# A change to a kernel

A Trainium2 kernel in Tile. Each change is traced through the code before it is run; then its result is given, and at the end why.

## The kernel

This version passes the check below.

~~~python
import math
from contextlib import ExitStack
import numpy as np
import concourse.bass as bass
import concourse.tile as tile
from concourse import mybir
from concourse.masks import make_identity
from concourse._compat import with_exitstack
F32 = mybir.dt.float32
AF = mybir.ActivationFunctionType
ALU = mybir.AluOpType
AX = mybir.AxisListType
PSUM = bass.MemoryType.PSUM
P = 128
EPS = 1e-5
NUM_HEADS = 16
HEAD_DIM = 32
N_GROUP = 4
TOPK_GROUP = 2
TOP_K = 2
def rope_table(seq_len, dim):
    pos = np.arange(seq_len, dtype=np.float32)[:, None]
    div = np.exp(np.arange(0, dim, 2, dtype=np.float32) * np.float32(-math.log(10000.0) / dim))
    angle = (pos * div.astype(np.float32)).astype(np.float64)
    pe = np.zeros((seq_len, dim), dtype=np.float32)
    pe[:, 0::2] = np.sin(angle)
    pe[:, 1::2] = np.cos(angle)
    return np.ascontiguousarray(pe.T)
@with_exitstack
def sandwich_kernel(
    ctx: ExitStack,
    tc: tile.TileContext,
    x: bass.AP,
    w_dkv: bass.AP,
    b_dkv: bass.AP,
    w_dq: bass.AP,
    b_dq: bass.AP,
    w_uk: bass.AP,
    b_uk: bass.AP,
    w_uv: bass.AP,
    b_uv: bass.AP,
    w_uq: bass.AP,
    b_uq: bass.AP,
    w_kr: bass.AP,
    b_kr: bass.AP,
    w_qr: bass.AP,
    b_qr: bass.AP,
    w_o: bass.AP,
    b_o: bass.AP,
    w_router_t: bass.AP,
    e_bias: bass.AP,
    w_up: bass.AP,
    w_down: bass.AP,
    shared_up: bass.AP,
    shared_down: bass.AP,
    pe_t: bass.AP,
    out: bass.AP,
):
    nc = tc.nc
    B, S, D = x.shape
    NE, _, INTER = w_up.shape
    HID = shared_up.shape[1]
    NT = S // P
    NK = D // P
    NI = INTER // P
    NH = HID // P
    NGRP = NUM_HEADS // 4
    SCALE = 1.0 / math.sqrt(HEAD_DIM)
    GSZ = NE // N_GROUP
    HALF = S // 2
    T = B * S
    I32 = mybir.dt.int32
    const = ctx.enter_context(tc.tile_pool(name="const", bufs=1))
    small = ctx.enter_context(tc.tile_pool(name="small", bufs=4))
    sh = ctx.enter_context(tc.tile_pool(name="sh", bufs=1))
    ps_s = ctx.enter_context(tc.tile_pool(name="ps_s", bufs=2, space=PSUM))
    ps_o = ctx.enter_context(tc.tile_pool(name="ps_o", bufs=4, space=PSUM))
    dram = ctx.enter_context(tc.tile_pool(name="dram", bufs=1, space=bass.MemoryType.DRAM))
    until_tail = ExitStack()
    sb = until_tail.enter_context(tc.tile_pool(name="sb", bufs=1))
    until_routed = ExitStack()
    at = until_routed.enter_context(tc.tile_pool(name="at", bufs=1))
    REGION = T + P
    NTILES = (TOP_K * T) // P + NE - 1
    table = dram.tile([NE * REGION + P, D], F32, name="table")
    y_rows = dram.tile([NTILES * P, D], F32, name="y_rows")
    x_rows = dram.tile([T, D], F32, name="x_rows")
    s_rows = dram.tile([T, D], F32, name="s_rows")
    def load_rows(src, b, name):
        t = sh.tile([P, NT, D], F32, tag="x", name=f"{name}_{b}", bufs=2)
        for i in range(NT):
            nc.sync.dma_start(t[:, i, :], src[b, i * P : (i + 1) * P, :])
        return t
    xs, res = {0: load_rows(x, 0, "x")}, {}
    none = sh.tile([P, D], F32, tag="ysh", name="none", bufs=2)
    nc.vector.memset(none, 0.0)
    nc.sync.dma_start(table[NE * REGION :, :], none)
    ident = const.tile([P, P], F32, name="ident")
    make_identity(nc, ident)
    eps_t = const.tile([P, 1], F32, name="eps_t")
    nc.vector.memset(eps_t, EPS)
    def chunked(src, name):
        t = const.tile([P, src.shape[0] // P, src.shape[1]], F32, name=name)
        nc.sync.dma_start(t, src.rearrange("(c p) n -> p c n", p=P))
        return t
    def column(src, name):
        t = const.tile([P, 1], F32, name=name)
        nc.sync.dma_start(t, src.rearrange("(p o) -> p o", o=1))
        return t
    def on_all_partitions(src, name):
        n = src.shape[0]
        t = const.tile([P, n], F32, name=name)
        nc.sync.dma_start(t, src.partition_broadcast(P))
        return t
    def content_weights(w, b, name):
        wt = const.tile([P, D], F32, name=f"w_{name}")
        nc.sync.dma_start(wt, w)
        bt = const.tile([P, NGRP], F32, name=f"b_{name}")
        with nc.allow_non_contiguous_dma(reason="a bias of 2 KB, once"):
            nc.sync.dma_start(bt, b.rearrange("(m p) -> p m", p=P))
        return wt, bt
    def rope_weights(w, b, name):
        wt = const.tile([P, NK, HEAD_DIM], F32, name=f"w_{name}")
        nc.sync.dma_start(wt, w.rearrange("(c p) d -> p c d", p=P))
        bt = const.tile([P, 1], F32, name=f"b_{name}")
        for s in range(4):
            nc.sync.dma_start(
                bt[s * HEAD_DIM : (s + 1) * HEAD_DIM, :], b.rearrange("(p o) -> p o", o=1)
            )
        return wt, bt
    wdkv, bdkv = chunked(w_dkv, "wdkv"), column(b_dkv, "bdkv")
    wdq, bdq = chunked(w_dq, "wdq"), column(b_dq, "bdq")
    wkr, bkr = rope_weights(w_kr, b_kr, "kr")
    wqr, bqr = rope_weights(w_qr, b_qr, "qr")
    pe = const.tile([P, S], F32, name="pe")
    for s in range(4):
        nc.sync.dma_start(pe[s * HEAD_DIM : (s + 1) * HEAD_DIM, :], pe_t)
    wuk, buk = content_weights(w_uk, b_uk, "uk")
    wuq, buq = content_weights(w_uq, b_uq, "uq")
    for t in (wuq, buq, wqr, bqr):
        nc.vector.tensor_scalar(t, t, SCALE, None, ALU.mult)
    wuv = const.tile([P, D], F32, name="wuv")
    nc.sync.dma_start(wuv, w_uv)
    buv = const.tile([P, NK], F32, name="buv")
    with nc.allow_non_contiguous_dma(reason="a bias of 2 KB, once"):
        nc.sync.dma_start(buv, b_uv.rearrange("(m p) -> p m", p=P))
    wo = chunked(w_o, "wo")
    bo = on_all_partitions(b_o, "bo")
    wr = chunked(w_router_t, "wr")
    ebias = on_all_partitions(e_bias, "ebias")
    tri = const.tile([P, NE, NE], F32, name="tri")
    nc.vector.memset(tri, 0.0)
    for i in range(1, NE):
        nc.vector.memset(tri[:, i, 0:i], 1.0)
    wsd = chunked(shared_down, "wsd")
    slots = [const.tile([P, NT, TOP_K], I32, name=f"slots_{b}") for b in range(B)]
    which = const.tile([P, B * NT, TOP_K, NE], F32, name="which")
    place = const.tile([P, B * NT, TOP_K], F32, name="place")
    weight = const.tile([P, B * NT, TOP_K], F32, name="weight")
    back = const.tile([P, B * NT, TOP_K], I32, name="back")
    counts = [const.tile([P, NE], F32, name=f"counts_{i}") for i in range(B + 1)]
    ones = const.tile([P, P], F32, name="ones")
    nc.vector.memset(ones, 1.0)
    nc.vector.memset(counts[0], 0.0)
    earlier = const.tile([P, P], F32, name="earlier")
    nc.gpsimd.memset(earlier, 1.0)
    nc.gpsimd.affine_select(
        out=earlier, in_=earlier, pattern=[[1, P]], compare_op=ALU.is_gt, fill=0.0,
        base=0, channel_multiplier=-1,
    )
    eR = const.tile([P, NE], F32, name="eR")
    nc.gpsimd.iota(eR, pattern=[[REGION, NE]], base=0, channel_multiplier=0,
                   allow_small_or_imprecise_dtypes=True)
    def norm_stats(rows, name):
        n = len(rows)
        mv = small.tile([P, n, 2], F32, tag="mv", name=f"mv_{name}")
        for i, r in enumerate(rows):
            st = small.tile([P, 6], F32, tag="st", name=f"st_{name}_{i}")
            nc.vector.bn_stats(st, r)
            nc.vector.bn_aggr(mv[:, i, :], st)
        rstd = small.tile([P, n], F32, tag="rstd", name=f"rstd_{name}")
        nc.scalar.activation(rstd, mv[:, :, 1], AF.Sqrt, bias=eps_t)
        nc.vector.reciprocal(rstd, rstd)
        return mv, rstd
    def normalize(dst, src, mv, rstd, i):
        nc.vector.tensor_scalar(
            dst, src, mv[:, i, 0:1], rstd[:, i : i + 1], ALU.subtract, ALU.mult
        )
    def turn_rows(rows, dstT, i, name):
        pt = ps_o.tile([P, NK, P], F32, tag="o", name=f"pt_{name}_{i}")
        for k in range(NK):
            nc.tensor.transpose(pt[:, k, :], rows[:, i, k * P : (k + 1) * P], ident)
        nc.scalar.copy(dstT[:, :, i * P : (i + 1) * P], pt)
    xnT, lat, vs, kq = {}, {}, {}, {}
    def norm_x(b):
        mv, rstd = norm_stats([xs[b][:, i, :] for i in range(NT)], f"a{b}")
        for i in range(NT):
            normalize(xs[b][:, i, :], xs[b][:, i, :], mv, rstd, i)
    def turn_x(b, i):
        if i == 0:
            xnT[b] = sh.tile([P, NK, S], F32, tag="xT", name=f"xnT_{b}", bufs=2)
        turn_rows(xs[b], xnT[b], i, f"a{b}")
        if i == NT - 1:
            del xs[b]
    def project(b, what):
        w, bias = {"ckv": (wdkv, bdkv), "cq": (wdq, bdq)}[what]
        ps = ps_o.tile([P, S], F32, tag="o", name=f"ps_{what}_{b}")
        for k in range(NK):
            nc.tensor.matmul(
                ps, lhsT=w[:, k, :], rhs=xnT[b][:, k, :], start=(k == 0), stop=(k == NK - 1)
            )
        t = at.tile([P, S], F32, tag=what, name=f"{what}_{b}")
        nc.scalar.activation(t, ps, AF.Identity, bias=bias)
        lat[b, what] = t
    def project_rope(b):
        ps = ps_o.tile([P, S], F32, tag="o", name=f"ps_rope_{b}")
        for k in range(NK):
            for s, w in enumerate((wkr, wkr, wqr, wqr)):
                nc.tensor.matmul(
                    ps[s * HEAD_DIM : (s + 1) * HEAD_DIM, :],
                    lhsT=w[:, k, :],
                    rhs=xnT[b][:, k, :],
                    start=(k == 0),
                    stop=(k == NK - 1),
                )
        half = P // 2
        for i, (what, bias) in enumerate((("kr", bkr), ("qr", bqr))):
            r = slice(i * half, (i + 1) * half)
            t = at.tile([P, S], F32, tag=what, name=f"{what}_{b}")[0:half, :]
            nc.vector.scalar_tensor_tensor(t, ps[r, :], bias[r, :], pe[r, :], ALU.add, ALU.mult)
            lat[b, what] = t
    def rope_scores(b, a):
        tiles = []
        for qt in (2 * a, 2 * a + 1):
            ps = ps_o.tile([P, S], F32, tag="o", name=f"ps_rope_{b}_{qt}")
            r0 = qt % 2 * HEAD_DIM
            nc.tensor.matmul(
                ps,
                lhsT=lat[b, "qr"][r0 : r0 + HEAD_DIM, qt * P : (qt + 1) * P],
                rhs=lat[b, "kr"][r0 : r0 + HEAD_DIM, :],
                start=True,
                stop=True,
            )
            tiles.append(ps)
        for qt, ps in zip((2 * a, 2 * a + 1), tiles):
            rope[b, qt] = at.tile([P, S], F32, tag="rope", name=f"rope_{b}_{qt}", bufs=NT)
            nc.scalar.copy(rope[b, qt], ps)
    def values(b, i):
        if i == 0:
            vs[b] = at.tile([P, NT, D], F32, tag="v", name=f"v_{b}")
        ps = ps_o.tile([P, D], F32, tag="o", name=f"ps_v_{b}_{i}")
        nc.tensor.matmul(
            ps, lhsT=lat[b, "ckv"][:, i * P : (i + 1) * P], rhs=wuv, start=True, stop=True
        )
        nc.scalar.copy(vs[b][:, i, :], ps)
    def heads(b, m):
        got = []
        for w, bias, c, tag in (
            (wuk, buk, lat[b, "ckv"], "k"),
            (wuq, buq, lat[b, "cq"], "q"),
        ):
            ps = ps_o.tile([P, S], F32, tag="o", name=f"ps_{tag}_{b}_{m}")
            nc.tensor.matmul(ps, lhsT=w[:, m * P : (m + 1) * P], rhs=c, start=True, stop=True)
            t = at.tile([P, S], F32, tag=tag, name=f"{tag}_{b}_{m}", bufs=2)
            nc.scalar.activation(t, ps, AF.Identity, bias=bias[:, m : m + 1])
            got.append(t)
        kq[b, m] = got
    NSTEP = NGRP * NT
    rope, probs, pTs, ctxs = {}, {}, {}, {}
    def scores(b, g):
        m, qt = divmod(g, NT)
        k, q = kq[b, m]
        tiles = []
        for h in range(4):
            if h % 2 == 0:
                tiles.append(ps_s.tile([P, 2, S], F32, tag="s", name=f"s_{b}_{g}_{h // 2}"))
            r0 = h * HEAD_DIM
            nc.tensor.matmul(
                tiles[-1][:, h % 2, :],
                lhsT=q[r0 : r0 + HEAD_DIM, qt * P : (qt + 1) * P],
                rhs=k[r0 : r0 + HEAD_DIM, :],
                start=True,
                stop=True,
            )
        pr = at.tile([P, 4, S], F32, tag="p", name=f"p_{b}_{g}", bufs=2)
        nmax = small.tile([P, 4], F32, tag="nmax", name=f"nmax_{b}_{g}")
        den = small.tile([P, 4], F32, tag="den", name=f"den_{b}_{g}")
        for h in range(4):
            nc.vector.tensor_tensor_reduce(
                out=pr[:, h, :],
                in0=tiles[h // 2][:, h % 2, :],
                in1=rope[b, qt],
                scale=-1.0,
                scalar=3.0e38,
                op0=ALU.add,
                op1=ALU.min,
                accum_out=nmax[:, h : h + 1],
            )
            nc.scalar.activation(
                pr[:, h, :],
                pr[:, h, :],
                AF.Exp,
                bias=nmax[:, h : h + 1],
                scale=-1.0,
                accum_out=den[:, h : h + 1],
            )
        probs[b, g] = pr, den
    def keys_first(b, g, a):
        m, qt = divmod(g, NT)
        if qt == 0 and a == 0:
            pTs[b, m] = at.tile([P, 4, NT, S], F32, tag="pT", name=f"pT_{b}_{m}")
        pr, _ = probs[b, g]
        for h in (2 * a, 2 * a + 1):
            pt = ps_o.tile([P, NT, P], F32, tag="o", name=f"pt_{b}_{g}_{h}")
            for c in range(NT):
                nc.tensor.transpose(pt[:, c, :], pr[:, h, c * P : (c + 1) * P], ident)
            to = pTs[b, m][:, h, :, qt * P : (qt + 1) * P]
            if h % 2 == 0:
                nc.vector.tensor_copy(to, pt)
            else:
                nc.scalar.copy(to, pt)
        if a == 1:
            del probs[b, g]
    def divide(b, g):
        pr, den = probs[b, g]
        rden = small.tile([P, 4], F32, tag="rden", name=f"rden_{b}_{g}")
        nc.vector.reciprocal(rden, den)
        for h in range(4):
            nc.gpsimd.tensor_scalar(
                pr[:, h, :], pr[:, h, :], rden[:, h : h + 1], 1.0, ALU.mult, ALU.mult
            )
    def weighted_sum(b, m):
        ps = ps_o.tile([P, S], F32, tag="o", name=f"o_{b}_{m}")
        pT = pTs.pop((b, m))
        for c in range(NT):
            for h in range(4):
                r0 = h * HEAD_DIM
                col = (4 * m + h) * HEAD_DIM
                nc.tensor.matmul(
                    ps[r0 : r0 + HEAD_DIM, :],
                    lhsT=vs[b][:, c, col : col + HEAD_DIM],
                    rhs=pT[:, h, c, :],
                    start=(c == 0),
                    stop=(c == NT - 1),
                )
        ctxs[b, m] = at.tile([P, S], F32, tag="ctx", name=f"ctx_{b}_{m}", bufs=5)
        nc.scalar.activation(ctxs[b, m], ps, AF.Identity, bias=buv[:, m : m + 1])
    ao, xT, sc_, comb_, chosen_, slot_ = {}, {}, {}, {}, {}, {}
    def project_out(b, i):
        if i == 0:
            ao[b] = sb.tile([P, NT, D], F32, tag="ao", name=f"ao_{b}")
            res[b] = load_rows(x, b, "res")
        ps = ps_o.tile([P, D], F32, tag="o", name=f"ps_ao_{b}_{i}")
        for c in range(NK):
            nc.tensor.matmul(
                ps,
                lhsT=ctxs[b, c][:, i * P : (i + 1) * P],
                rhs=wo[:, c, :],
                start=(c == 0),
                stop=(c == NK - 1),
            )
        nc.vector.tensor_tensor(ao[b][:, i, :], ps, bo, ALU.add)
    def residual(b):
        rows = [ao[b][:, i, :] for i in range(NT)]
        mv, rstd = norm_stats(rows, f"o{b}")
        for i, r in enumerate(rows):
            normalize(r, r, mv, rstd, i)
            xb = res[b][:, i, :]
            nc.gpsimd.tensor_tensor(xb, xb, r, ALU.add)
            r0 = b * S + i * P
            nc.sync.dma_start(x_rows[r0 : r0 + P, :], xb)
    def norm_f(b):
        mv, rstd = norm_stats([res[b][:, i, :] for i in range(NT)], f"f{b}")
        for i in range(NT):
            normalize(ao[b][:, i, :], res[b][:, i, :], mv, rstd, i)
        del res[b]
    def turn_f(b, i):
        if i == 0:
            late = b == B - 1
            xT[b] = sh.tile(
                [P, NK, S], F32, tag="x" if late else "xT", name=f"xT_{b}", bufs=2
            )
        turn_rows(ao[b], xT[b], i, f"f{b}")
    def top(values, n, k, per, name):
        shape = [P, per, n, n]
        other = values.unsqueeze(2).to_broadcast(shape)
        this = values.unsqueeze(3).to_broadcast(shape)
        gt = sb.tile(shape, F32, tag=f"gt{n}", name=f"gt_{name}")
        nc.vector.tensor_tensor(gt, other, this, ALU.is_gt)
        eq = sb.tile(shape, F32, tag=f"eq{n}", name=f"eq_{name}")
        nc.vector.tensor_tensor(eq, other, this, ALU.is_equal)
        before = tri[:, 0:n, 0:n].unsqueeze(1).to_broadcast(shape)
        nc.vector.tensor_tensor(eq, eq, before, ALU.mult)
        nc.vector.tensor_tensor(gt, gt, eq, ALU.add)
        chosen = sb.tile([P, per, n], F32, tag=f"chosen{n}", name=f"chosen_{name}", bufs=2)
        nc.vector.tensor_reduce(chosen, gt, AX.X, ALU.add)
        nc.vector.tensor_scalar(chosen, chosen, float(k), None, ALU.is_lt)
        return chosen
    def logits(b):
        ps = ps_o.tile([P, S], F32, tag="o", name=f"ps_r_{b}")
        pr = ps[:, 0 : NT * NE].rearrange("p (t e) -> p t e", e=NE)
        for i in range(NT):
            for k in range(NK):
                nc.tensor.matmul(
                    pr[:, i, :],
                    lhsT=xT[b][:, k, i * P : (i + 1) * P],
                    rhs=wr[:, k, :],
                    start=(k == 0),
                    stop=(k == NK - 1),
                )
        sc = sb.tile([P, NT, NE], F32, tag="sc", name=f"sc_{b}")
        nc.scalar.activation(sc, pr, AF.Sigmoid)
        sc_[b] = sc
    def groups(b):
        sc = sc_[b]
        s = sb.tile([P, NT, NE], F32, tag="sm", name=f"s_{b}")
        nc.vector.tensor_tensor(s, sc, ebias.unsqueeze(1).to_broadcast([P, NT, NE]), ALU.add)
        assert GSZ == 4
        sg = s.rearrange("p t (g e) -> p (t g) e", e=GSZ)
        two = sb.tile([P, NT * N_GROUP, 6], F32, tag="two", name=f"two_{b}")
        nc.vector.tensor_tensor(two[:, :, 0:3], sg[:, :, 0:3], sg[:, :, 1:4], ALU.add)
        nc.vector.tensor_tensor(two[:, :, 3:5], sg[:, :, 0:2], sg[:, :, 2:4], ALU.add)
        nc.vector.tensor_tensor(two[:, :, 5:6], sg[:, :, 0:1], sg[:, :, 3:4], ALU.add)
        gs = sb.tile([P, NT, N_GROUP], F32, tag="gs", name=f"gs_{b}")
        nc.vector.tensor_reduce(gs.rearrange("p t g -> p (t g)"), two, AX.X, ALU.max)
        gm = top(gs, N_GROUP, TOPK_GROUP, NT, f"g_{b}")
        gmb = gm.rearrange("p t g -> p (t g)").unsqueeze(2).to_broadcast([P, NT * N_GROUP, GSZ])
        nc.vector.tensor_tensor(sg, sg, gmb, ALU.mult)
        chosen_[b] = (s, sb.tile([P, NT, NE], F32, tag="chosen", name=f"chosen_{b}"))
    def experts(b, a):
        s, chosen = chosen_[b]
        h = NT // 2
        got = top(s[:, a * h : (a + 1) * h, :], NE, TOP_K, h, f"e_{b}_{a}")
        nc.vector.tensor_copy(chosen[:, a * h : (a + 1) * h, :], got)
    def weights(b):
        chosen = chosen_[b][1]
        comb = sb.tile([P, NT, NE], F32, tag="comb", name=f"comb_{b}")
        nc.vector.tensor_tensor(comb, chosen, sc_[b], ALU.mult)
        total = sb.tile([P, NT], F32, tag="total", name=f"total_{b}")
        nc.vector.tensor_reduce(total, comb, AX.X, ALU.add)
        nc.vector.tensor_scalar(total, total, 1e-20, None, ALU.add)
        nc.vector.reciprocal(total, total)
        nc.vector.tensor_tensor(
            comb, comb, total.unsqueeze(2).to_broadcast([P, NT, NE]), ALU.mult
        )
        comb_[b] = comb
    def assign(b):
        chosen = chosen_[b][1]
        cum = sb.tile([P, NT + 1, NE], F32, tag="cum", name=f"cum_{b}")
        nc.vector.memset(cum[:, 0, :], 0.0)
        for i in range(NT):
            nc.vector.tensor_tensor(cum[:, i + 1, :], cum[:, i, :], chosen[:, i, :], ALU.add)
        ps = ps_o.tile([P, S], F32, tag="o", name=f"ps_pos_{b}")
        pos = ps[:, 0 : (NT + 1) * NE].rearrange("p (t e) -> p t e", e=NE)
        nc.tensor.matmul(pos, lhsT=ones, rhs=cum, start=True, stop=False)
        nc.tensor.matmul(pos[:, 0:NT, :], lhsT=earlier, rhs=chosen, start=False, stop=True)
        nc.vector.tensor_tensor(counts[b + 1], pos[:, NT, :], counts[b], ALU.add)
        base = sb.tile([P, NE], F32, tag="base", name=f"base_{b}")
        nc.vector.tensor_tensor(base, counts[b], eR, ALU.add)
        slot = sb.tile([P, NT, NE], F32, tag="slot", name=f"slot_{b}")
        nc.vector.tensor_tensor(
            slot, pos[:, 0:NT, :], base.unsqueeze(1).to_broadcast([P, NT, NE]), ALU.add
        )
        mine = sb.tile([P, NT, NE], F32, tag="mine", name=f"mine_{b}")
        nc.vector.tensor_tensor(mine, slot, chosen, ALU.mult)
        pl = place[:, b * NT : (b + 1) * NT, :]
        total = sb.tile([P, NT], F32, tag="stotal", name=f"stotal_{b}")
        nc.vector.tensor_reduce(total, mine, AX.X, ALU.add)
        nc.vector.tensor_reduce(pl[:, :, 1], mine, AX.X, ALU.max)
        nc.vector.tensor_tensor(pl[:, :, 0], total, pl[:, :, 1], ALU.subtract)
        nc.vector.tensor_copy(slots[b], pl)
        slot_[b] = slot
    def unordered(put):
        tc.declare_no_dep(put.ins, group="scatter", reason="the scatters write different rows")
        tc.add_to_no_dep_group("scatter", put.ins)
    def scatter(idx, src):
        unordered(
            nc.gpsimd.indirect_dma_start(
                out=table[:, :],
                out_offset=bass.IndirectOffsetOnAxis(ap=idx, axis=0),
                in_=src,
                in_offset=None,
            )
        )
    def send(b, i):
        for j in range(TOP_K):
            scatter(slots[b][:, i, j : j + 1], ao[b][:, i, :])
    def note(b):
        mine = sb.tile([P, NT, NE], F32, tag="mine", name=f"mine2_{b}")
        r = slice(b * NT, (b + 1) * NT)
        for j in range(TOP_K):
            wh = which[:, r, j, :]
            nc.vector.tensor_tensor(
                wh, slot_[b], place[:, r, j].unsqueeze(2).to_broadcast([P, NT, NE]), ALU.is_equal
            )
            nc.vector.tensor_tensor(mine, wh, comb_[b], ALU.mult)
            nc.vector.tensor_reduce(weight[:, r, j], mine, AX.X, ALU.add)
    hT, wsu_, ysum = {}, {}, {}
    def load_wsu(b, a, i):
        if (b, a, i) not in wsu_ and b < B:
            wsu = sh.tile([P, NK, INTER], F32, tag="wsu", name=f"wsu_{b}_{a}_{i}", bufs=2)
            cols = shared_up[:, i * P : i * P + INTER]
            nc.sync.dma_start(wsu, cols.rearrange("(c p) i -> p c i", p=P))
            wsu_[b, a, i] = wsu
    def shared_up_chunk(b, a, i, late):
        if i % NI == 0:
            load_wsu(b, a, i)
            load_wsu(b + (a and i + NI == NH), a ^ (i + NI == NH), (i + NI) % NH)
        if i == 0:
            hT[b] = sh.tile([P, NH, HALF], F32, tag="hT", name=f"hT_{b}_{a}")
        if late:
            ps = ps_s.tile([P, 2, S], F32, tag="s", name=f"h_{b}_{a}_{i}")[:, 0, :]
        else:
            ps = ps_o.tile([P, S], F32, tag="o", name=f"h_{b}_{a}_{i}")
        for k in range(NK):
            nc.tensor.matmul(
                ps[:, 0:HALF],
                lhsT=wsu_[b, a, i - i % NI][:, k, (i % NI) * P : (i % NI + 1) * P],
                rhs=xT[b][:, k, a * HALF : (a + 1) * HALF],
                start=(k == 0),
                stop=(k == NK - 1),
            )
        nc.scalar.activation(hT[b][:, i, :], ps[:, 0:HALF], AF.Relu)
        nc.vector.tensor_tensor(hT[b][:, i, :], hT[b][:, i, :], hT[b][:, i, :], ALU.mult)
    def shared_down_tile(b, a, t, half, finish):
        c = b * NT + 2 * a + t
        if half == 0:
            ysum[c] = ps_o.tile([P, D], F32, tag="o", name=f"y_{b}_{a}_{t}")
        for i in range(half * NH // 2, (half + 1) * NH // 2):
            nc.tensor.matmul(
                ysum[c],
                lhsT=hT[b][:, i, t * P : (t + 1) * P],
                rhs=wsd[:, i, :],
                start=(i == 0),
                stop=(i == NH - 1),
            )
        if half == 1:
            finish(ysum.pop(c), c)
    def store_shared(ps, c):
        y = sh.tile([P, D], F32, tag="ysh", name=f"ysh_{c}", bufs=2)
        nc.scalar.copy(y, ps)
        nc.sync.dma_start(s_rows[c * P : (c + 1) * P, :], y)
    UP, DOWN = 1.72, 3.43
    def shared_list(b, finish, late=False):
        got = []
        for a in range(2):
            got += [(UP, lambda a=a, i=i: shared_up_chunk(b, a, i, late)) for i in range(NH)]
            got += [
                (DOWN, lambda a=a, t=t, i=i: shared_down_tile(b, a, t, i, finish))
                for t in range(NT // 2)
                for i in range(2)
            ]
        return got
    def plan():
        n = counts[B]
        NQ = T // P
        steps = sb.tile([P, NTILES + 1], F32, tag="gs", name="steps")
        nc.gpsimd.iota(steps, pattern=[[1, NTILES + 1]], base=0, channel_multiplier=0,
                       allow_small_or_imprecise_dtypes=True)
        zeros = sh.tile([P, D], F32, tag="ysh", name="zeros", bufs=2)
        nc.vector.memset(zeros, 0.0)
        pads = sb.tile([P, NE], I32, tag="base", name="pads")
        nc.vector.tensor_tensor(pads, n, eR, ALU.add)
        for e in range(NE):
            queue = nc.sync if e % 2 else nc.scalar
            row = queue.value_load(pads[0:1, e : e + 1], min_val=0, max_val=NE * REGION - P)
            unordered(queue.dma_start(table[bass.ds(row, P), :], zeros))
        full = sb.tile([P, NE], F32, tag="stotal", name="full")
        nc.vector.tensor_scalar(full, n, 1.0 / P, None, ALU.mult)
        big = sb.tile([P, NE, NQ], F32, tag="gt16", name="big")
        nc.vector.tensor_tensor(
            big,
            full.unsqueeze(2).to_broadcast([P, NE, NQ]),
            steps[:, 0:NQ].unsqueeze(1).to_broadcast([P, NE, NQ]),
            ALU.is_gt,
        )
        tiles = sb.tile([P, NE], F32, tag="sc", name="tiles")
        nc.vector.tensor_reduce(tiles, big, AX.X, ALU.add)
        ends = sb.tile([P, NE, NE], F32, tag="eq16", name="ends")
        nc.vector.tensor_tensor(
            ends, tri[:, 0:NE, 0:NE], tiles.unsqueeze(1).to_broadcast([P, NE, NE]), ALU.mult
        )
        first = sb.tile([P, NE], F32, tag="sm", name="first")
        nc.vector.tensor_reduce(first, ends, AX.X, ALU.add)
        last = sb.tile([P, NE], F32, tag="chosen", name="last")
        nc.vector.tensor_tensor(last, first, tiles, ALU.add)
        shape = [P, NTILES, NE]
        at = steps[:, 0:NTILES].unsqueeze(2).to_broadcast(shape)
        cmp = sh.tile(shape, F32, tag="hT", name="cmp")
        expert = sb.tile([P, NTILES], F32, tag="cum", name="expert")
        nc.vector.tensor_tensor(cmp, at, last.unsqueeze(1).to_broadcast(shape), ALU.is_ge)
        nc.vector.tensor_reduce(expert, cmp, AX.X, ALU.add)
        begun = sb.tile([P, NTILES], F32, tag="slot", name="begun")
        nc.vector.tensor_tensor(cmp, at, first.unsqueeze(1).to_broadcast(shape), ALU.is_ge)
        nc.vector.tensor_tensor(cmp, cmp, first.unsqueeze(1).to_broadcast(shape), ALU.mult)
        nc.vector.tensor_reduce(begun, cmp, AX.X, ALU.max)
        row = sb.tile([P, NTILES], F32, tag="mine", name="row")
        nc.vector.tensor_tensor(row, steps[:, 0:NTILES], begun, ALU.subtract)
        used = sb.tile([P, NTILES], F32, tag="two", name="used")
        nc.vector.tensor_scalar(used, expert, float(NE), float(P), ALU.is_lt, ALU.mult)
        nc.vector.tensor_tensor(row, row, used, ALU.mult)
        nc.vector.tensor_scalar(used, expert, float(REGION), None, ALU.mult)
        lists = sb.tile([P, 3, NTILES], I32, tag="lists", name="lists")
        nc.vector.memset(lists[:, 2, 0:NBUF], 1)
        nc.vector.tensor_tensor(
            lists[:, 2, NBUF:], expert[:, NBUF:], expert[:, : NTILES - NBUF], ALU.not_equal
        )
        nc.vector.tensor_tensor(lists[:, 0, :], row, used, ALU.add)
        nc.vector.tensor_scalar(lists[:, 1, :], expert, float(NE - 1), None, ALU.min)
        shift = sb.tile([P, NE], F32, tag="comb", name="shift")
        nc.vector.scalar_tensor_tensor(shift, first, float(P), eR, ALU.mult, ALU.subtract)
        shape = [P, B * NT, TOP_K, NE]
        nc.vector.tensor_tensor(
            which, which, shift.unsqueeze(1).unsqueeze(1).to_broadcast(shape), ALU.mult
        )
        moved = sb.tile([P, B * NT, TOP_K], F32, tag="gt4", name="moved")
        nc.vector.tensor_reduce(moved, which, AX.X, ALU.add)
        nc.vector.tensor_tensor(back, moved, place, ALU.add)
        return lists
    NBUF = 3
    def routed(rt, lists):
        xg, xgT, hg = {}, {}, {}
        sets = []
        for i in range(NBUF):
            sets.append((
                rt.tile([P, NK, INTER], F32, name=f"set_up_{i}"),
                rt.tile([P, NI, D], F32, name=f"set_down_{i}"),
            ))
        def fetch_rows(j):
            row = nc.sync.value_load(lists[0:1, 0, j : j + 1], min_val=0, max_val=NE * REGION)
            xg[j] = rt.tile([P, D], F32, tag="xg", name=f"xg_{j}", bufs=4)
            nc.sync.dma_start(xg[j], table[bass.ds(row, P), :])
        def fetch_weights(j):
            e = nc.sync.value_load(lists[0:1, 1, j : j + 1], min_val=0, max_val=NE - 1)
            load = nc.sync.value_load(lists[0:1, 2, j : j + 1], min_val=0, max_val=1)
            wu, wd = sets[j % NBUF]
            nc.sync.dma_start(
                wu, w_up[bass.ds(e, 1)].rearrange("o (c p) i -> p (o c) i", p=P), cond=load
            )
            nc.sync.dma_start(
                wd, w_down[bass.ds(e, 1)].rearrange("o (c p) d -> p (o c) d", p=P), cond=load
            )
        def turn(j):
            pt = ps_o.tile([P, NK, P], F32, tag="o", name=f"pt_g_{j}")
            for k in range(NK):
                nc.tensor.transpose(pt[:, k, :], xg[j][:, k * P : (k + 1) * P], ident)
            xgT[j] = rt.tile([P, NK, P], F32, tag="xgT", name=f"xgT_{j}", bufs=4)
            nc.scalar.copy(xgT[j], pt)
        def up(j):
            ph = ps_s.tile([P, 2, S], F32, tag="s", name=f"hg_{j}")
            for i in range(NI):
                for k in range(NK):
                    nc.tensor.matmul(
                        ph[:, 0, i * P : (i + 1) * P],
                        lhsT=sets[j % NBUF][0][:, k, i * P : (i + 1) * P],
                        rhs=xgT[j][:, k, :],
                        start=(k == 0),
                        stop=(k == NK - 1),
                    )
            h = rt.tile([P, NI * P], F32, tag="hgT", name=f"hgT_{j}", bufs=4)
            nc.scalar.activation(h, ph[:, 0, 0 : NI * P], AF.Relu)
            nc.vector.tensor_tensor(h, h, h, ALU.mult)
            hg[j] = h
        def down(j):
            py = ps_o.tile([P, D], F32, tag="o", name=f"yg_{j}")
            for i in range(NI):
                nc.tensor.matmul(
                    py,
                    lhsT=hg[j][:, i * P : (i + 1) * P],
                    rhs=sets[j % NBUF][1][:, i, :],
                    start=(i == 0),
                    stop=(i == NI - 1),
                )
            y = sh.tile([P, D], F32, tag="ysh", name=f"ysb_{j}", bufs=2)
            nc.vector.tensor_copy(y, py)
            nc.scalar.dma_start(y_rows[j * P : (j + 1) * P, :], y)
        AHEAD = 3
        for j in range(AHEAD):
            fetch_rows(j)
        for j in range(NBUF - 1):
            fetch_weights(j)
        turn(0)
        for j in range(NTILES + 1):
            if j + 1 < NTILES:
                turn(j + 1)
            if j < NTILES:
                up(j)
            if j > 0:
                down(j - 1)
            if j + AHEAD < NTILES:
                fetch_rows(j + AHEAD)
            if j + NBUF - 1 < NTILES:
                fetch_weights(j + NBUF - 1)
    def prepare(c, with_shared):
        t = end.tile([P, 4, D], F32, tag="end", name=f"end_{c}", bufs=SLOTS)
        nc.sync.dma_start(t[:, 0, :], x_rows[c * P : (c + 1) * P, :])
        if with_shared:
            nc.sync.dma_start(t[:, 1, :], s_rows[c * P : (c + 1) * P, :])
        for j in range(TOP_K):
            nc.gpsimd.indirect_dma_start(
                out=t[:, 2 + j, :],
                out_offset=None,
                in_=y_rows[:, :],
                in_offset=bass.IndirectOffsetOnAxis(ap=back[:, c, j : j + 1], axis=0),
            )
        return t
    SLOTS, LEAD = 10, 6
    def complete(c, t, shared=None):
        acc = t[:, 1, :]
        nc.vector.scalar_tensor_tensor(
            acc, t[:, 2, :], weight[:, c, 0:1], acc if shared is None else shared,
            ALU.mult, ALU.add,
        )
        nc.vector.scalar_tensor_tensor(
            acc, t[:, 3, :], weight[:, c, 1:2], acc, ALU.mult, ALU.add
        )
        mv, rstd = norm_stats([acc], f"y{c}")
        off = small.tile([P, 1], F32, tag="off", name=f"off_{c}")
        nc.vector.scalar_tensor_tensor(
            off, mv[:, 0, 0:1], -1.0, rstd, ALU.mult, ALU.mult
        )
        nc.scalar.activation(acc, acc, AF.Identity, bias=off, scale=rstd)
        nc.gpsimd.tensor_tensor(acc, acc, t[:, 0, :], ALU.add)
        while stores:
            stores.pop()()
        b, i = divmod(c, NT)
        stores.append(lambda: nc.sync.dma_start(out[b, i * P : (i + 1) * P, :], acc))
    stores = []
    LATE = 2
    BUDGET = 6.4
    BRIDGE = 7.0
    MM = 0.858
    waiting = []
    def beside(b, g):
        now, e, n = [], b - 1, b + 1
        add = lambda cost, f, *args: now.append((cost, lambda: f(*args)))
        if e >= 0:
            if g in (2, 3):
                for i in (2 * g - 4, 2 * g - 3):
                    add(4 * MM, project_out, e, i)
            if g == 4:
                add(0, residual, e)
            if g == 5:
                add(0, norm_f, e)
            if g == 6:
                for i in range(NT):
                    add(0.44, turn_f, e, i)
            if g == 7:
                add(3.5, logits, e)
                add(0, groups, e)
            if g in (8, 9):
                add(0, experts, e, g - 8)
            if g == 9:
                add(0, weights, e)
            if g == 10:
                add(0.5, assign, e)
            if g in (11, 12):
                for i in (2 * g - 22, 2 * g - 21):
                    add(0, send, e, i)
            if g == 12:
                add(0, note, e)
        if b < B:
            m, r = divmod(g, NT)
            if g == 0:
                add(MM, rope_scores, b, 1)
            if g == 1:
                for i in range(NT):
                    add(MM, values, b, i)
            if r == 2 and m + 1 < NGRP:
                add(2 * MM, heads, b, m + 1)
        if n < B:
            if g == 5:
                now.append((0, lambda: xs.__setitem__(n, load_rows(x, n, "x"))))
            if g == 7:
                add(0, norm_x, n)
            if g in (9, 10):
                for i in (2 * g - 18, 2 * g - 17):
                    add(0.44, turn_x, n, i)
            if g == 11:
                add(4 * MM, project, n, "cq")
            if g == 12:
                add(4 * MM, project, n, "ckv")
            if g == 13:
                add(4 * MM, project_rope, n)
            if g == 14:
                add(2 * MM, heads, n, 0)
            if g == 15:
                add(MM, rope_scores, n, 0)
        return now
    with tc.manual_schedule(engines={mybir.EngineType.PE}):
        norm_x(0)
        for i in range(NT):
            turn_x(0, i)
        for what in ("ckv", "cq"):
            project(0, what)
        project_rope(0)
        heads(0, 0)
        rope_scores(0, 0)
        prev = None
        for b in range(B + 1):
            for g in range(NSTEP):
                if b == B and g > 12:
                    continue
                if b < B:
                    scores(b, g)
                now = beside(b, g)
                spent = sum(cost for cost, _ in now)
                at_hand = (b, g // NT - 1) if g >= NT else (b - 1, NGRP - 1)
                if g % NT == 1 and at_hand in pTs:
                    weighted_sum(*at_hand)
                    spent += 4 * MM
                if prev is not None:
                    keys_first(*prev, 0)
                if b < B:
                    divide(b, g)
                budget = BUDGET if b < B else BRIDGE if g >= 4 else 0
                while waiting and spent < budget:
                    now.append(waiting.pop(0))
                    spent += now[-1][0]
                for cost, f in now:
                    f()
                if prev is not None:
                    keys_first(*prev, 1)
                prev = (b, g) if b < B else None
                if g == 7 and 0 < b < B - LATE:
                    waiting += shared_list(b - 1, store_shared)
            if b == B - 1:
                waiting += shared_list(B - LATE - 1, store_shared)
        for cost, f in waiting:
            f()
    until_routed.close()
    lists = plan()
    rt = until_tail.enter_context(tc.tile_pool(name="rt", bufs=1))
    with tc.manual_schedule(engines={mybir.EngineType.PE, mybir.EngineType.SP}):
        routed(rt, lists)
    until_tail.close()
    end = ctx.enter_context(tc.tile_pool(name="end", bufs=1))
    with tc.manual_schedule(engines={mybir.EngineType.PE, mybir.EngineType.SP}):
        early, items, ups, downs = iter(range((B - LATE) * NT)), [], 0, 0
        for b in range(B - LATE, B):
            late = iter(range(b * NT, (b + 1) * NT))
            for cost, f in shared_list(b, lambda ps, c: complete(c, ready.pop(c), ps), True):
                ups += cost == UP
                downs += cost == DOWN
                done = cost == DOWN and downs % 2 == 0
                items.append((f, next(late) if done else None))
                if done or cost == UP and ups % 2 == 0:
                    c = next(early, None)
                    if c is not None:
                        items.append((lambda c=c: complete(c, ready.pop(c)), c))
        items += [(lambda c=c: complete(c, ready.pop(c)), c) for c in early]
        order = [c for _, c in items if c is not None]
        ready = {}
        for f, c in [(None, None)] * LEAD + items:
            if f is not None:
                f()
            if (f is None or c is not None) and order:
                n = order.pop(0)
                ready[n] = prepare(n, n < (B - LATE) * NT)
        stores.pop()()
_INS = [
    "L0_attn_x",
    "L0_attn_W_DKV", "L0_attn_b_DKV", "L0_attn_W_DQ", "L0_attn_b_DQ",
    "L0_attn_W_UK", "L0_attn_b_UK", "L0_attn_W_UV", "L0_attn_b_UV",
    "L0_attn_W_UQ", "L0_attn_b_UQ", "L0_attn_W_KR", "L0_attn_b_KR",
    "L0_attn_W_QR", "L0_attn_b_QR", "L0_attn_W_O", "L0_attn_b_O",
    "L0_ffn_router_weight", "L0_ffn_e_bias", "L0_ffn_w_up", "L0_ffn_w_down",
    "L0_ffn_shared_up", "L0_ffn_shared_down",
]
def kernel(**inputs):
    import concourse.bacc as bacc
    from concourse.bass_utils import run_bass_kernel_spmd
    nc = bacc.Bacc("TRN2", target_bir_lowering=False, num_devices=1)
    arrays, args = {}, []
    def give(name, a):
        arrays[name] = np.ascontiguousarray(a)
        args.append(
            nc.dram_tensor(name, a.shape, mybir.dt.from_np(a.dtype), kind="ExternalInput").ap()
        )
    for name in _INS:
        a = np.asarray(inputs[name])
        give(f"in_{name}_dram", a.T if name == "L0_ffn_router_weight" else a)
    shape = tuple(inputs["L0_attn_x"].shape)
    give("pe_dram", rope_table(shape[1], HEAD_DIM))
    args.append(nc.dram_tensor("out_0_dram", shape, F32, kind="ExternalOutput").ap())
    with tile.TileContext(nc) as tc:
        sandwich_kernel(tc, *args)
    r = run_bass_kernel_spmd(nc, [arrays], core_ids=[0])
    return r.results[0]["out_0_dram"]
~~~

## The check

Each version is built for the chip and then run in the instruction-level simulator with its race detector on. The run must end, and the outputs must be finite and agree with the reference within bounds. A version can fail by a data race, a semaphore race, a deadlock, NaN or inf, wrong values, a read of memory that it has not written, or a refusal by the build. The simulator fills memory that was never written with NaN and refuses most reads of bytes that still belong to an earlier tile. Tile gives a tile its slot at its first write; tiles of one tag take their slots in the order in which the code first writes them, while other ready work may be reordered; a deadlock over slots is found when the kernel is built.

## Change 1, to the kernel above

~~~diff
--- before.py
+++ after.py
@@ -65,6 +65,7 @@
     NI = INTER // P
     NH = HID // P
     NGRP = NUM_HEADS // 4
+    NBLK = S // HEAD_DIM
     SCALE = 1.0 / math.sqrt(HEAD_DIM)
     GSZ = NE // N_GROUP
     HALF = S // 2
@@ -87,12 +88,12 @@
     x_rows = dram.tile([T, D], F32, name="x_rows")
     s_rows = dram.tile([T, D], F32, name="s_rows")
     def load_rows(src, b, name):
-        t = sh.tile([P, NT, D], F32, tag="x", name=f"{name}_{b}", bufs=2)
+        t = sh.tile([P, NT, D], F32, tag="x", name=f"{name}_{b}")
         for i in range(NT):
             nc.sync.dma_start(t[:, i, :], src[b, i * P : (i + 1) * P, :])
         return t
     xs, res = {0: load_rows(x, 0, "x")}, {}
-    none = sh.tile([P, D], F32, tag="ysh", name="none", bufs=2)
+    none = sh.tile([P, D], F32, tag="ysh", name="none")
     nc.vector.memset(none, 0.0)
     nc.sync.dma_start(table[NE * REGION :, :], none)
     ident = const.tile([P, P], F32, name="ident")
@@ -154,7 +155,6 @@
         nc.vector.memset(tri[:, i, 0:i], 1.0)
     wsd = chunked(shared_down, "wsd")
     slots = [const.tile([P, NT, TOP_K], I32, name=f"slots_{b}") for b in range(B)]
-    which = const.tile([P, B * NT, TOP_K, NE], F32, name="which")
     place = const.tile([P, B * NT, TOP_K], F32, name="place")
     weight = const.tile([P, B * NT, TOP_K], F32, name="weight")
     back = const.tile([P, B * NT, TOP_K], I32, name="back")
@@ -266,7 +266,7 @@
             got.append(t)
         kq[b, m] = got
     NSTEP = NGRP * NT
-    rope, probs, pTs, ctxs = {}, {}, {}, {}
+    rope, probs, pBs, turned, pTs, ctxs = {}, {}, {}, {}, {}, {}
     def scores(b, g):
         m, qt = divmod(g, NT)
         k, q = kq[b, m]
@@ -305,12 +305,12 @@
                 accum_out=den[:, h : h + 1],
             )
         probs[b, g] = pr, den
-    def keys_first(b, g, a):
+    def keys_first(b, g):
         m, qt = divmod(g, NT)
-        if qt == 0 and a == 0:
+        if qt == 0:
             pTs[b, m] = at.tile([P, 4, NT, S], F32, tag="pT", name=f"pT_{b}_{m}")
-        pr, _ = probs[b, g]
-        for h in (2 * a, 2 * a + 1):
+        pr, _ = probs.pop((b, g))
+        for h in range(2):
             pt = ps_o.tile([P, NT, P], F32, tag="o", name=f"pt_{b}_{g}_{h}")
             for c in range(NT):
                 nc.tensor.transpose(pt[:, c, :], pr[:, h, c * P : (c + 1) * P], ident)
@@ -319,8 +319,29 @@
                 nc.vector.tensor_copy(to, pt)
             else:
                 nc.scalar.copy(to, pt)
-        if a == 1:
-            del probs[b, g]
+    def blocks(b, g):
+        m, qt = divmod(g, NT)
+        if qt == 0:
+            pBs[b, m] = at.tile([P, 2, NBLK, NT, HEAD_DIM], F32, tag="pB", name=f"pB_{b}_{m}")
+        pr, _ = probs[b, g]
+        nc.vector.transpose(
+            pBs[b, m][:, :, :, qt, :], pr[:, 2:4, :].rearrange("p h (n q) -> p h n q", q=HEAD_DIM)
+        )
+        if qt == NT - 1:
+            pB = pBs.pop((b, m)).rearrange("p h n t q -> p (h n) (t q)")
+            rows = dram.tile([2 * NBLK, HEAD_DIM, S], F32, tag="p_rows", name=f"p_rows_{b}_{m}",
+                             bufs=2)
+            for s in range(4):
+                nc.sync.dma_start(
+                    rows[:, :, s * P : (s + 1) * P].rearrange("n k x -> k n x"),
+                    pB[s * HEAD_DIM : (s + 1) * HEAD_DIM],
+                )
+            turned[b, m] = rows
+    def put_together(b, m):
+        nc.sync.dma_start(
+            pTs[b, m][:, 2:4].rearrange("p h c x -> p (h c) x"),
+            turned.pop((b, m)).rearrange("(n j) k x -> (j k) n x", j=4),
+        )
     def divide(b, g):
         pr, den = probs[b, g]
         rden = small.tile([P, 4], F32, tag="rden", name=f"rden_{b}_{g}")
@@ -343,8 +364,15 @@
                     start=(c == 0),
                     stop=(c == NT - 1),
                 )
-        ctxs[b, m] = at.tile([P, S], F32, tag="ctx", name=f"ctx_{b}_{m}", bufs=5)
-        nc.scalar.activation(ctxs[b, m], ps, AF.Identity, bias=buv[:, m : m + 1])
+        t = ctxs[b, m] = at.tile([P, S], F32, tag="ctx", name=f"ctx_{b}_{m}", bufs=4)
+        lo, hi = slice(0, P // 2), slice(P // 2, P)
+        nc.scalar.activation(t[lo, :], ps[lo, :], AF.Identity, bias=buv[lo, m : m + 1])
+        nc.scalar.activation(
+            t[hi, :].rearrange("p (t s q) -> p s t q", s=4, q=HEAD_DIM),
+            ps[hi, :].rearrange("p (s t q) -> p s t q", s=4, q=HEAD_DIM),
+            AF.Identity,
+            bias=buv[hi, m : m + 1],
+        )
     ao, xT, sc_, comb_, chosen_, slot_ = {}, {}, {}, {}, {}, {}
     def project_out(b, i):
         if i == 0:
@@ -378,7 +406,7 @@
         if i == 0:
             late = b == B - 1
             xT[b] = sh.tile(
-                [P, NK, S], F32, tag="x" if late else "xT", name=f"xT_{b}", bufs=2
+                [P, NK, S], F32, tag="x" if late else "xT", name=f"xT_{b}", bufs=1 if late else 2
             )
         turn_rows(ao[b], xT[b], i, f"f{b}")
     def top(values, n, k, per, name):
@@ -489,7 +517,7 @@
         mine = sb.tile([P, NT, NE], F32, tag="mine", name=f"mine2_{b}")
         r = slice(b * NT, (b + 1) * NT)
         for j in range(TOP_K):
-            wh = which[:, r, j, :]
+            wh = sb.tile([P, NT, NE], F32, tag="which", name=f"which_{b}_{j}")
             nc.vector.tensor_tensor(
                 wh, slot_[b], place[:, r, j].unsqueeze(2).to_broadcast([P, NT, NE]), ALU.is_equal
             )
@@ -537,7 +565,7 @@
         if half == 1:
             finish(ysum.pop(c), c)
     def store_shared(ps, c):
-        y = sh.tile([P, D], F32, tag="ysh", name=f"ysh_{c}", bufs=2)
+        y = sh.tile([P, D], F32, tag="ysh", name=f"ysh_{c}")
         nc.scalar.copy(y, ps)
         nc.sync.dma_start(s_rows[c * P : (c + 1) * P, :], y)
     UP, DOWN = 1.72, 3.43
@@ -551,13 +579,13 @@
                 for i in range(2)
             ]
         return got
-    def plan():
+    def plan(rt):
         n = counts[B]
         NQ = T // P
         steps = sb.tile([P, NTILES + 1], F32, tag="gs", name="steps")
         nc.gpsimd.iota(steps, pattern=[[1, NTILES + 1]], base=0, channel_multiplier=0,
                        allow_small_or_imprecise_dtypes=True)
-        zeros = sh.tile([P, D], F32, tag="ysh", name="zeros", bufs=2)
+        zeros = sh.tile([P, D], F32, tag="ysh", name="zeros")
         nc.vector.memset(zeros, 0.0)
         pads = sb.tile([P, NE], I32, tag="base", name="pads")
         nc.vector.tensor_tensor(pads, n, eR, ALU.add)
@@ -607,14 +635,24 @@
         )
         nc.vector.tensor_tensor(lists[:, 0, :], row, used, ALU.add)
         nc.vector.tensor_scalar(lists[:, 1, :], expert, float(NE - 1), None, ALU.min)
-        shift = sb.tile([P, NE], F32, tag="comb", name="shift")
-        nc.vector.scalar_tensor_tensor(shift, first, float(P), eR, ALU.mult, ALU.subtract)
+        shift = sb.tile([P, NE + 1], F32, tag="comb", name="shift")
+        nc.vector.memset(shift[:, 0:1], 0.0)
+        nc.vector.scalar_tensor_tensor(shift[:, 1:], first, float(P), eR, ALU.mult, ALU.subtract)
+        by = sb.tile([P, NE], F32, tag="chosen", name="by")
+        nc.vector.tensor_tensor(by, shift[:, 1:], shift[:, 0:NE], ALU.subtract)
         shape = [P, B * NT, TOP_K, NE]
+        over = rt.tile(shape, F32, name="over")
         nc.vector.tensor_tensor(
-            which, which, shift.unsqueeze(1).unsqueeze(1).to_broadcast(shape), ALU.mult
+            over,
+            place.unsqueeze(3).to_broadcast(shape),
+            eR.unsqueeze(1).unsqueeze(1).to_broadcast(shape),
+            ALU.is_ge,
+        )
+        nc.vector.tensor_tensor(
+            over, over, by.unsqueeze(1).unsqueeze(1).to_broadcast(shape), ALU.mult
         )
         moved = sb.tile([P, B * NT, TOP_K], F32, tag="gt4", name="moved")
-        nc.vector.tensor_reduce(moved, which, AX.X, ALU.add)
+        nc.vector.tensor_reduce(moved, over, AX.X, ALU.add)
         nc.vector.tensor_tensor(back, moved, place, ALU.add)
         return lists
     NBUF = 3
@@ -671,7 +709,7 @@
                     start=(i == 0),
                     stop=(i == NI - 1),
                 )
-            y = sh.tile([P, D], F32, tag="ysh", name=f"ysb_{j}", bufs=2)
+            y = rt.tile([P, D], F32, tag="ysb", name=f"ysb_{j}", bufs=2)
             nc.vector.tensor_copy(y, py)
             nc.scalar.dma_start(y_rows[j * P : (j + 1) * P, :], y)
         AHEAD = 3
@@ -728,6 +766,7 @@
     stores = []
     LATE = 2
     BUDGET = 6.4
+    BEFORE = 3.4
     BRIDGE = 7.0
     MM = 0.858
     waiting = []
@@ -769,9 +808,9 @@
             if r == 2 and m + 1 < NGRP:
                 add(2 * MM, heads, b, m + 1)
         if n < B:
-            if g == 5:
+            if g == 6:
                 now.append((0, lambda: xs.__setitem__(n, load_rows(x, n, "x"))))
-            if g == 7:
+            if g == 8:
                 add(0, norm_x, n)
             if g in (9, 10):
                 for i in (2 * g - 18, 2 * g - 17):
@@ -803,24 +842,33 @@
                     continue
                 if b < B:
                     scores(b, g)
+                if prev is not None:
+                    blocks(*prev)
+                    if prev[1] % NT == NT - 1:
+                        put_together(prev[0], prev[1] // NT)
                 now = beside(b, g)
-                spent = sum(cost for cost, _ in now)
+                total, spent = sum(cost for cost, _ in now), 0
                 at_hand = (b, g // NT - 1) if g >= NT else (b - 1, NGRP - 1)
-                if g % NT == 1 and at_hand in pTs:
-                    weighted_sum(*at_hand)
-                    spent += 4 * MM
-                if prev is not None:
-                    keys_first(*prev, 0)
+                behind = g % NT == 1 and at_hand in pTs
+                if behind:
+                    total += 4 * MM
+                budget = BUDGET if b < B else BRIDGE if g >= 4 else 0
+                while waiting and total < budget:
+                    now.append(waiting.pop(0))
+                    total += now[-1][0]
+                if prev is not None and not behind:
+                    keys_first(*prev)
                 if b < B:
                     divide(b, g)
-                budget = BUDGET if b < B else BRIDGE if g >= 4 else 0
-                while waiting and spent < budget:
-                    now.append(waiting.pop(0))
-                    spent += now[-1][0]
-                for cost, f in now:
-                    f()
-                if prev is not None:
-                    keys_first(*prev, 1)
+                for cost, f in now + [(0, None)]:
+                    if behind and (spent >= BEFORE or f is None):
+                        weighted_sum(*at_hand)
+                        if prev is not None:
+                            keys_first(*prev)
+                        behind = False
+                    if f is not None:
+                        f()
+                        spent += cost
                 prev = (b, g) if b < B else None
                 if g == 7 and 0 < b < B - LATE:
                     waiting += shared_list(b - 1, store_shared)
@@ -829,8 +877,8 @@
         for cost, f in waiting:
             f()
     until_routed.close()
-    lists = plan()
     rt = until_tail.enter_context(tc.tile_pool(name="rt", bufs=1))
+    lists = plan(rt)
     with tc.manual_schedule(engines={mybir.EngineType.PE, mybir.EngineType.SP}):
         routed(rt, lists)
     until_tail.close()
~~~

### Trace

**Step 1. Hunks in order.**
- `NBLK = S // HEAD_DIM` is new.
- `load_rows` drops `bufs=2` (tag "x", pool `sh`, now one slot). `none`, `ysh` and `zeros` do the same on tag "ysh".
- The constant `which` goes.
- `keys_first` handles heads 0 and 1 in one call and pops `probs`.
- `blocks` (new) does a Vector transpose of heads 2 and 3 into tag "pB" (`at`), then four DMAs into DRAM tag "p_rows" (`bufs=2`).
- `put_together` (new) does one DMA from there into `pTs[b, m][:, 2:4]`.
- `weighted_sum`: tag "ctx" goes from 5 slots to 4, with two activations, the upper one permuting columns.
- `turn_f`: the late xT takes one slot of "x".
- `note` uses a temporary, tag "which".
- `plan(rt)` computes `moved` from `over` and `by`. `ysb` moves to `rt`.
- `BEFORE = 3.4` is added. `load_rows` and `norm_x` shift to g = 6 and 8.
- The main loop places `weighted_sum` inside the `now` list. `rt` opens before `plan`.

**Step 2. Sizes.** `beside` gives `project_out` two rows per step over g = 2, 3, so NT = 4, S = 512 and NSTEP = 16. D = 512 by NGRP against `wuk` slices, and NBLK = 16. PSUM: "s" has 2 slots of 2 banks and "o" has 4 slots of one bank, which fills all 8 banks.

**Step 3. Is the block transpose laid out correctly?** The Vector engine transposes 32×32 blocks. That gives `pB[32s+k, h, n, qt, q]` = probability of query 128qt+32s+q, key 32n+k. The DMAs store `rows[16h+n, k, 128s+32t+q]`. `put_together` reads "(n j) k x -> (j k) n x" with j = 4: row 16h+4c+j goes to partition 32j+k, column group 4h+c. Key 128c+32j+k is on its own partition, so keys are right. Queries come out ordered (s, t, q).

**Step 4. Is that order undone?** Heads 2 and 3 write PSUM partitions 64 to 127. The second activation reads "(s t q)" and writes "(t s q)" for `hi` only. Element 128s+32t+q lands at 128t+32s+q. Bias uses `buv[hi, ...]`, on the same partitions. The values agree. Step 3 and this one together leave no wrong-value path here.

**Step 5. Who writes what `blocks` and `put_together` touch?** `divide(b, g)` scales `pr` one trip earlier, and `blocks(*prev)` comes before `keys_first(*prev)` pops it. At prev qt = 3, `pTs[b, m]` exists since qt = 0. The rows are written in full by four DMAs covering x 0..511. Every name is defined before use.

**Step 6. Tag "x" with one slot.** `res[e]` is taken at g = 2 and last read by `norm_f` at g = 5. `xs[n]` is loaded at g = 6 and turned at g = 9, 10. The next `res` comes at g = 2 of the next batch. For b = B, `res[B-1]` ends at g = 5 and late `xT` begins at g = 6. The lifetimes do not overlap in program order.

**Step 7. Tag "ctx" with four slots.** ctx(b-1, 0..3) are written at g = 5, 9, 13 and next g = 1. `project_out` reads them at g = 2, 3. ctx(b, 0) comes at g = 5. Four is enough.

**Step 8. `plan`.** `place` for expert e lies in [e·REGION, e·REGION+T), so `is_ge` against `eR` is 1 for experts 0..e. The sum of `by` telescopes to shift[e], since column 0 of `shift` is set to 0. "chosen" is reused by `by` after `last` has been consumed by the first `cmp`. Correct.

**Step 9. Space.** pB takes 2·16·4·32·4 = 16384 bytes. Against it go 8 KiB (x), 2 KiB (ysh), 2 KiB (ctx) and 512·B bytes (`which`). Net growth is small, and B is not printed, so no total is formed.

**Step 10. Where does `weighted_sum` now fall against its neighbours?** Take b = 1, g = 1. prev = (1, 0), at_hand = (0, 3), which is in `pTs`, so `behind` is true. `beside(1, 1)` adds nothing under `e >= 0`. Under b < B it adds `add(MM, values, b, i)` four times. The loop tests `spent >= BEFORE` before each item:
- before `values(1, 0)`: 0
- before `values(1, 1)`: 0.858
- before `values(1, 2)`: 1.716
- before `values(1, 3)`: 2.574
- next item, or the closing None: 3.432 ≥ 3.4, so `weighted_sum(0, 3)` is issued.

All four `values` calls precede it. Before the change, `weighted_sum` came ahead of every item of `now`.

**Step 11. Can `values(1, 0)` get its slot?** It makes `vs[b] = at.tile([P, NT, D], F32, tag="v", ...)`. The pool is `at` with bufs=1 and there is no override, so "v" has one slot, held by v_0. v_0 is still to be read by `lhsT=vs[b][:, c, col : col + HEAD_DIM]` in `weighted_sum(0, 3)`. The first write of v_1 is `nc.scalar.copy(vs[b][:, i, :], ps)`, so that copy has to wait for matmuls that come later in the code.

**Step 12. Can the Tensor engine reach those matmuls anyway?** PE is under `manual_schedule`, so its order is code order: ps_v_1_0, ps_v_1_1, ps_v_1_2, ps_v_1_3, then o_0_3. All five are tag "o" in `ps_o` with four slots. The four ps_v tiles are each freed only by their copy into v_1. The fifth, `ps = ps_o.tile(..., name=f"o_{b}_{m}")`, needs one of those four slots.
- o_0_3 waits for ps_v_1_0 to be released.
- ps_v_1_0 waits for its copy into v_1.
- v_1 waits for v_0's slot.
- v_0 waits for the matmuls into o_0_3.

The cycle closes. Reordering on ScalarE does not help, since every copy out of the four tiles targets v_1.

**Step 13. Does another trip escape it?** b = 0 has at_hand = (-1, 3), absent, so no cycle arises. Every 1 ≤ b < B meets it at g = 1. With LATE = 2 and the use of B - LATE - 1, B is above 1. Trips g = 5, 9, 13 read the same batch's v and are harmless in this respect.

**Step 14. Weighing.** The transposed path, the column order, the shortened tags and the `plan` rewrite hold up. The cycle between the single "v" slot and the four "o" banks does not depend on timing and would be found when slots are assigned. A space refusal is possible but not supported by a total. The forecast is a deadlock found at build, at batch 1, step 1.

Verdict before the run: it deadlocks (chance of passing: 4 in 100).

### Result

The version deadlocked.

~~~text
DeadlockException: Deadlock detected!
Tile cum_1_3096 (needed by I-3097, InstMemset from kernel.py::478) is waiting for a slot of tag 'cum' of pool 'sb' (bufs=1); all of that tag's slots are held by cum_0_1862.
Tile wsu_0_0_4_1706 (needed by I-1707, InstDMACopy from kernel.py::531) is waiting for a slot of tag 'wsu' of pool 'sh' (bufs=2); all of that tag's slots are held by wsu_0_0_0_1687, wsu_0_0_2_1689.
Tile x_2_1536 (needed by I-1537, InstDMACopy from kernel.py::93) is waiting for a slot of tag 'x' of pool 'sh' (bufs=1); all of that tag's slots are held by res_0_1246.
Tile v_1_1163 (needed by I-1166, InstTensorCopy from kernel.py::255) is waiting for a slot of tag 'v' of pool 'at' (bufs=1); all of that tag's slots are held by v_0_362.
Tile o_0_3_1176 (needed by I-1177, InstMatmult from kernel.py::360) is waiting for a slot of tag 'o' of pool 'ps_o' (bufs=4); all of that tag's slots are held by ps_v_1_0_1164, ps_v_1_1_1167, ps_v_1_2_1170, ps_v_1_3_1173.
If the tiles on a line above must be live at the same time, raise bufs= for their tag or give some of them another tag.
  line 934, in kernel: with tile.TileContext(nc) as tc:
~~~

## Trying a fix

Steps 10 to 12 found it: v_1_1163 waits for v_0_362, and o_0_3_1176 for the four slots held by ps_v_1_0_1164 to ps_v_1_3_1173. At g = 1 `weighted_sum` must precede `values`; that costs no SBUF, unlike a second "v" slot.

~~~diff
--- before.py
+++ after.py
@@ -862,5 +862,5 @@
                     divide(b, g)
                 for cost, f in now + [(0, None)]:
-                    if behind and (spent >= BEFORE or f is None):
+                    if behind and (g == 1 or spent >= BEFORE or f is None):
                         weighted_sum(*at_hand)
                         if prev is not None:
~~~

At g = 1 the matmuls into o_0_3 now come first, so v_0 is released before any ps_v tile has to be copied into v_1. Lowering `BEFORE` to admit three `values` calls could still fail with a `ysum` tile open. Steps 5, 9 and 13 keep the new placement. The x, cum and wsu lines look like consequences of the stalled Tensor queue. What remains is a space refusal or a fault in the new DRAM path; neither shows in the code. Chance of passing: 83 in 100.

The patched version passed the check.

The run confirms that `weighted_sum` before the `values` items at g = 1 removes the deadlock; the patched version was not run on a chip. The patch cures the fault. It gives up the `values` work placed ahead of the previous batch's last weighted sum. "At g = 1 `weighted_sum` must precede `values`" is too strong: a second "v" slot, 8192 bytes per partition, is another place to mend, its space untested.

## Why change 1 failed

The slot of a single-slot tag passes on only after the last access to the tile that holds it, and tiles of one tag are first written in code order. So o_0_3 has to take its "o" slot after the four ps_v tiles, whatever else may be reordered. If the last reader of the old tile in such a slot stands behind work that feeds the new one, and writes to the same PSUM tag as that work, that work must leave it a PSUM slot. In the original kernel `weighted_sum` was called before any item of `now`, so the old values were finished with first.

On a chip. The build stops while the instructions are being ordered, so no program exists and nothing reaches a chip.

The trace in hindsight. The forecast was right, and for the reported cause. Steps 10, 11 and 12 hold and decide the case. The message's x_2 also confirms the inference in step 13 that B is above 1. The doubt about space in step 9 is settled by the patched version, which keeps every allocation. Its pass likewise supports steps 3, 4 and 8 on the column order and the telescoped shifts, under the simulator's check.

To carry over. When a change moves the last reader of a tile behind work for the next tile in the same slot, trace the new order where one tile follows the other, here at the batch boundary. Count whether tiles that wait to be copied into the next tile can hold every slot of the tag that the reader writes to. Since tiles of one tag are first written in code order, this can close a cycle even on an engine that is free to reorder.
